# A change to a kernel

A Trainium2 kernel in Tile for eight cores. Each change is traced through the code before it is run; then its result is given, and at the end why.

## The inputs

From the reference program:

~~~python
kernel_name = 'mk_adaln_d1_jaxref_r4_ba4b26'
~~~

The reference program's inputs, by name, type and shape, before any split over the cores:

~~~text
L0_attn_inputs: bfloat16 [8, 1024, 256]
L0_attn_w_in: bfloat16 [768, 256]
L0_attn_w_out: bfloat16 [256, 256]
L0_attn_b_out: bfloat16 [256]
L0_ffn_W_r: bfloat16 [256, 256]
L0_ffn_W_k: bfloat16 [256, 256]
L0_ffn_W_v: bfloat16 [256, 256]
L0_ffn_mu_r: bfloat16 [256]
L0_ffn_mu_k: bfloat16 [256]
L0_c: bfloat16 [8, 256]
L0_wmod: bfloat16 [256, 1536]
~~~

## The kernel

This version passes the check below. Parts that the changes do not touch are left out, as marked.

~~~python
import concourse.bass as bass
import concourse.tile as tile
from concourse import mybir
from concourse.libnrt import ArmIdentity, get_dma_mask_from_physical, logical_to_physical_core_id
BF = mybir.dt.bfloat16
F32 = mybir.dt.float32
ALU = mybir.AluOpType
ACT = mybir.ActivationFunctionType
AX = ("core_a", "core_b", "hbm")
NB = 8
H, HD = 16, 16
EPS = 1e-5
def input_shard_spec():
    return {"L0_attn_inputs": (AX, None, None), "L0_c": (AX, None)}
def _target(arm):
    base = arm.logical - arm.logical % 8
    phys = logical_to_physical_core_id(base)
    return phys, ArmIdentity(phys, n=128).pa
def kernel(tc, ins, outs):
    nc = tc.nc
    x_d, w_in_d, w_out_d, b_out_d = (ins[k] for k in ("L0_attn_inputs", "L0_attn_w_in", "L0_attn_w_out", "L0_attn_b_out"))
    wr_d, wk_d, wv_d = ins["L0_ffn_W_r"], ins["L0_ffn_W_k"], ins["L0_ffn_W_v"]
    mur_d, muk_d, c_d, wmod_d = ins["L0_ffn_mu_r"], ins["L0_ffn_mu_k"], ins["L0_c"], ins["L0_wmod"]
    out_d = outs[0]
    RING = 2
    DVE_RATE, PE_RATE = 0.9, 0.32
    ACCS = 1
    LAG = 4
    import contextlib
    with contextlib.ExitStack() as st:
        cst = st.enter_context(tc.sbuf_pool(name="cst", bufs=1))
        wk = st.enter_context(tc.sbuf_pool(name="wk", bufs=8))
        pp = st.enter_context(tc.sbuf_pool(name="pp", bufs=LAG + 4))
        ps_s = st.enter_context(tc.psum_pool(name="ps_s", bufs=RING))
        ps_a = st.enter_context(tc.psum_pool(name="ps_a", bufs=ACCS))
        ps_m = st.enter_context(tc.psum_pool(name="ps_m", bufs=8 - ACCS - 2 * RING))
        st.enter_context(tc.manual_schedule())
        xs = cst.tile([128, NB, 256], BF, name="xs")
        xv = x_d[0, :, :].rearrange("(b p) d -> p b d", p=128)
        win = cst.tile([128, 6, 256], BF, name="win")
        wiv = w_in_d[:, :].rearrange("(k p) d -> p k d", p=128)
        wmod = cst.tile([128, 2, 1536], BF, name="wmod")
        wmv = wmod_d[:, :].rearrange("(k p) e -> p k e", p=128)
        ccol = cst.tile([128, 2], BF, name="ccol")
        bcol = cst.tile([128, 2], BF, name="bcol")
        mur = cst.tile([128, 2], BF, name="mur")
        muk = cst.tile([128, 2], BF, name="muk")
        wout = cst.tile([128, 2, 256], BF, name="wout")
        wr = cst.tile([128, 2, 256], BF, name="wr")
        wkk = cst.tile([128, 2, 256], BF, name="wkk")
        wv = cst.tile([128, 2, 256], BF, name="wv")
# ... lines 52 to 63 left out
        onesb = cst.tile([128, 512], BF, name="onesb")
        nc.vector.memset(onesb[:], 1.0)
        ident = cst.tile([128, 128], BF, name="ident")
        nc.gpsimd.affine_select(out=ident[:], in_=onesb[:, 0:128], compare_op=ALU.is_equal, fill=0.0, base=0,
                                pattern=[[-1, 128]], channel_multiplier=1)
        neghalf = cst.tile([128, 4], F32, name="neghalf")
        nc.gpsimd.memset(neghalf[:], -0.5)
        hm8 = cst.tile([128, 8], F32, name="hm8")
# ... lines 72 to 76 left out
        hm = cst.tile([128, 4], F32, name="hm")
        nc.vector.tensor_tensor(out=hm[:], in0=hm8[:, 0:4], in1=hm8[:, 4:8], op=ALU.add)
        KT = cst.tile([128, 2, 1024], BF, name="KT")
        QM = cst.tile([128, 2, 2, 4, 128], BF, name="QM")
        QM8 = cst.tile([128, NB - 2, 2, 8, 128], BF, name="QM8")
        V = cst.tile([128, NB, H, HD + 1], BF, name="V")
        h2T = cst.tile([128, 2, 1026], BF, name="h2T")
        xb = cst.tile([128, NB, 256], BF, name="xb")
        y = cst.tile([128, NB, 256], BF, name="y")
        rec = cst.tile([128, NB, H], F32, name="rec")
        recv = cst.tile([128, 8, NB, 256], BF, name="recv")
        flag = cst.tile([1, 16], F32, name="flag")
        flags = cst.tile([1, 8, 16], F32, name="flags")
        flagi = cst.tile([1, 1], mybir.dt.int32, name="flagi")
        def warm(out, n):
            nc.tensor.matmul(out, lhsT=onesb[:, 0:128], rhs=onesb[:, 0:n], start=True, stop=True, skip_group_check=True)
        wu = ps_s.tile([128, 512], F32, name="wu", tag="S")
        for _ in range(6):
            warm(wu[:], 512)
        sil = cst.tile([128, 2, 2], BF, name="sil")
        def mod_col(out, m):
            for k in range(2):
                for s in range(2):
                    nc.tensor.matmul(out, lhsT=wmod[:, k, m * 128:(m + 1) * 128], rhs=sil[:, k, s:s + 1],
                                     start=(k + s == 0), stop=(k + s == 2))
        modT = cst.tile([128, 12], F32, name="modT")
        winT = cst.tile([128, 2, 768], BF, name="winT")
        def ln_stats(src, name):
            st6 = wk.tile([128, 6], F32, name=name + "st", tag=name + "st")
            nc.vector.bn_stats(out=st6[:], in_=src)
            mv = wk.tile([128, 2], F32, name=name + "mv", tag=name + "mv")
            nc.vector.bn_aggr(out=mv[:], in_=st6[:])
            ve = wk.tile([128, 1], F32, name=name + "ve", tag=name + "ve")
            nc.vector.tensor_scalar(out=ve[:], in0=mv[:, 1:2], scalar1=EPS, scalar2=None, op0=ALU.add)
            rs = wk.tile([128, 1], F32, name=name + "rs", tag=name + "rs")
            nc.gpsimd.tensor_tensor(out=rs[:], in0=ve[:], in1=neghalf[:, 0:1], op=ALU.pow)
            return mv[:, 0:1], rs[:]
        mv1 = cst.tile([128, NB, 2], F32, name="mv1")
        ve1 = cst.tile([128, NB], F32, name="ve1")
        rs1 = cst.tile([128, NB], F32, name="rs1")
        def ln1_moments(i):
            st6 = wk.tile([128, 6], F32, name="l1st", tag="l1st")
            nc.vector.bn_stats(out=st6[:], in_=xs[:, i, :])
            nc.vector.bn_aggr(out=mv1[:, i, :], in_=st6[:])
        def ln1_rstd(lo, hi):
            nc.vector.tensor_scalar(out=ve1[:, lo:hi], in0=mv1[:, lo:hi, 1], scalar1=EPS, scalar2=None, op0=ALU.add)
            nc.gpsimd.tensor_tensor(out=rs1[:, lo:hi], in0=ve1[:, lo:hi], in1=neghalf[:, 0:hi - lo], op=ALU.pow)
        def ln_apply(src, mv, rs, name):
            xn = wk.tile([128, 256], BF, name=name + "xn", tag=name + "xn")
            nc.vector.tensor_scalar(out=xn[:], in0=src, scalar1=mv, scalar2=rs, op0=ALU.subtract, op1=ALU.mult)
            return xn
        def to_T(xn, dst, sc, bi, name, act=False):
            pts = [ps_m.tile([128, 2, 128], BF, name=name, tag="m") for _ in range(2 if act else 1)] * (1 if act else 2)
            for k in range(2):
                nc.tensor.transpose(pts[k][:, k, :], xn[:, k * 128:(k + 1) * 128], ident[:])
            for k in range(2):
                if act and k == 0:
                    nc.scalar.activation(out=dst(k), in_=pts[k][:, k, :], func=ACT.Identity, scale=sc[:, k:k + 1], bias=bi[:, k:k + 1])
                else:
                    nc.vector.tensor_scalar(out=dst(k), in0=pts[k][:, k, :], scalar1=sc[:, k:k + 1], scalar2=bi[:, k:k + 1],
                                            op0=ALU.mult, op1=ALU.add)
        def prep(b, early=False):
            xn = []
            for i in (b, b + 1):
                xn.append(ln_apply(xs[:, i, :], mv1[:, i, 0:1], rs1[:, i:i + 1], "l1"))
                if not early and i == b:
                    yield 1, 0.26, 0
            yield 2, 0.64, 0.26
            hT = wk.tile([128, 2, 2, 128], BF, name="hT", tag="hT")
            pts = [ps_m.tile([128, 2, 2, 128], BF, name="phT", tag="m") for _ in range(2 if early else 1)] * (1 if early else 2)
            for k in range(2):
                for i in range(2):
                    nc.tensor.transpose(pts[k][:, k, i, :], xn[i][:, k * 128:(k + 1) * 128], ident[:])
            for k in range(2):
                sc, bi = modT[:, 2 + k:3 + k], modT[:, k:k + 1]
                if early and k == 0:
                    nc.scalar.activation(out=hT[:, k], in_=pts[k][:, k], func=ACT.Identity, scale=sc, bias=bi)
                else:
                    nc.vector.tensor_scalar(out=hT[:, k], in0=pts[k][:, k], scalar1=sc, scalar2=bi, op0=ALU.mult, op1=ALU.add)
            if early:
                yield
            else:
                yield 2, 0, 0.26
            tok = slice(b * 128, (b + 2) * 128)
            qk = []
            for s in range(2):
                pk = ps_m.tile([128, 2, 256], F32, name="pqk", tag="m")
                qk.append(pk)
                for g in range(2):
                    if not early and s + g:
                        yield 1, 0.6 * g, 0.26
                    for k in range(2):
                        nc.tensor.matmul(pk[:, g, :], lhsT=winT[:, k, s * 256 + g * 128:s * 256 + (g + 1) * 128],
                                         rhs=hT[:, k].rearrange("p b q -> p (b q)"), start=(k == 0), stop=(k == 1))
                if s == 0:
                    qT = wk.tile([128, 2, 256], BF, name="qT", tag="qT")
                    nc.vector.tensor_copy(out=qT[:], in_=pk[:])
                elif early:
                    nc.scalar.activation(out=KT[:, :, tok], in_=pk[:], func=ACT.Copy)
                else:
                    nc.vector.tensor_copy(out=KT[:, :, tok], in_=pk[:])
            q4 = qT[:].rearrange("p g (b q) -> p b g q", b=2)
            if early:
                nc.scalar.activation(out=QM[:, b:b + 2, :, 3, :], in_=q4, func=ACT.Copy, scale=hm[:, 3:4])
                for e in range(3):
                    nc.vector.tensor_scalar(out=QM[:, b:b + 2, :, e, :], in0=q4, scalar1=hm[:, e:e + 1], scalar2=None, op0=ALU.mult)
            else:
                for e in range(8):
                    if e % 2 == 0:
                        yield 1, 0.52, 0
                    nc.vector.tensor_scalar(out=QM8[:, b - 2:b, :, e, :], in0=q4, scalar1=hm8[:, e:e + 1], scalar2=None, op0=ALU.mult)
            yield 1, 0, 0.26
            pv = ps_m.tile([128, 2, 256], F32, name="pv", tag="m")
            for i in range(2):
                for k in range(2):
                    nc.tensor.matmul(pv[:, i, :], lhsT=hT[:, k, i, :], rhs=winT[:, k, 512:768], start=(k == 0), stop=(k == 1))
                if i == 0 and not early:
                    yield 1, 0.6, 0.26
            nc.vector.tensor_copy(out=V[:, b:b + 2, :, 0:HD], in_=pv[:].rearrange("p b (h d) -> p b h d", h=H))
        def ln1_late():
            for i in range(4, NB):
                ln1_moments(i)
                yield 1, 0.45, 0
            ln1_rstd(4, NB)
            yield 3, 0, 0
        W = {}
        gates = cst.tile([128, 4], F32, name="gates")
        mus = cst.tile([128, 8], F32, name="mus")
        bbc = cst.tile([128, 256], BF, name="bbc")
        def weights2():
            pm = ps_m.tile([128, 8], F32, name="pmod", tag="m")
# ... lines 208 to 215 left out
            for o, m, f in ((0, 4, 1.0), (2, 10, 0.5)):
                sg = cst.tile([128, 2], F32, name=f"sg{o}")
                nc.vector.tensor_scalar(out=sg[:], in0=modT[:, m:m + 2], scalar1=0.0, scalar2=2.0 * f, op0=ALU.is_ge, op1=ALU.mult)
                ab = cst.tile([128, 2], F32, name=f"ab{o}")
# ... lines 220 to 229 left out
            bg = cst.tile([128, 2], F32, name="bg")
            nc.vector.tensor_tensor(out=bg[:], in0=bcol[:], in1=gates[:, 0:2], op=ALU.mult)
            bls = []
            for k in range(2):
                bl = cst.tile([128, 128], BF, name=f"bl{k}")
# ... lines 235 to 237 left out
            pb = ps_m.tile([128, 256], F32, name="pb", tag="m")
# ... lines 239 to 242 left out
            def tr(src, name):
                pt = ps_m.tile([128, 2, 256], BF, name=name, tag="m")
                for k in range(2):
                    for e in range(2):
                        nc.tensor.transpose(pt[:, k, e * 128:(e + 1) * 128], src[:, e, k * 128:(k + 1) * 128], ident[:])
                return pt
            for src, o, name in ((wout, 0, "woT"), (wv, 2, "wvT")):
                g = cst.tile([128, 2, 256], BF, name=name + "g")
                for e in range(2):
                    nc.vector.tensor_scalar(out=g[:, e, :], in0=src[:, e, :], scalar1=gates[:, o + e:o + e + 1], scalar2=None, op0=ALU.mult)
                yield 1, 0.33, 0.26
                pt = tr(g, name + "p")
                t = cst.tile([128, 2, 256], BF, name=name)
                nc.vector.tensor_copy(out=t[:], in_=pt[:])
                W[name] = t
                yield 1, 0.4, 0
            for src, o, name in ((wkk, 4, "wkT"), (wr, 0, "wrT")):
                pt = tr(src, name + "p")
                W[name] = [cst.tile([128, 2, 256], BF, name=f"{name}{s}") for s in range(2)]
                for s in range(2):
                    for k in range(2):
                        nc.vector.tensor_scalar(out=W[name][s][:, k, :], in0=pt[:, k, :], scalar1=mus[:, o + 2 * s + k:o + 2 * s + k + 1], scalar2=None, op0=ALU.mult)
                yield 1, 1.03, 0.26
        A = {}
        def normalise(i, acc):
            nc.vector.reciprocal(out=rec[:, i, :], in_=acc[:, :, HD])
            A[i] = wk.tile([128, H, HD], BF, name="A", tag="A")
            nc.vector.tensor_tensor(out=A[i][:], in0=acc[:, :, 0:HD], in1=rec[:, i, :].unsqueeze(2).to_broadcast([128, H, HD]), op=ALU.mult)
        def post(i, tail=False):
            gap = 2 if i < 6 else 1
            pt = ps_m.tile([128, 2, 128], BF, name="paT", tag="m")
            Af = A[i][:].rearrange("p h d -> p (h d)")
            for k in range(2):
                nc.tensor.transpose(pt[:, k, :], Af[:, k * 128:(k + 1) * 128], ident[:])
            aT = wk.tile([128, 2, 128], BF, name="aT", tag="aT")
            nc.vector.tensor_copy(out=aT[:], in_=pt[:])
            for b in ([0, 1] if i == 0 else [i + 1] if i + 1 < NB else []):
                nc.gpsimd.tensor_tensor(out=xb[:, b, :], in0=xs[:, b, :], in1=bbc[:], op=ALU.add)
            yield gap, 0.34, 0.26
            po = ps_m.tile([128, 256], F32, name="po", tag="m")
            for k in range(2):
                nc.tensor.matmul(po[:], lhsT=aT[:, k, :], rhs=W["woT"][:, k, :], start=(k == 0), stop=(k == 1))
            x1 = wk.tile([128, 256], BF, name="x1", tag="x1")
            nc.vector.tensor_tensor(out=x1[:], in0=po[:], in1=xb[:, i, :], op=ALU.add)
            if not tail:
                yield 1, 0.5, 0
            stats = ln_stats(x1[:], "l2")
            yield 2, 0.26, 0
            xn = ln_apply(x1[:], *stats, "l2")
            yield gap, 0.5, 0.13
            o = 2 + i * 128
            to_T(xn, lambda k: h2T[:, k, o:o + 128], modT[:, 8:10], modT[:, 6:8], "ph2T", act=tail)
            pk = ps_m.tile([128, 2, 128], F32, name="pfk", tag="m")
            kr = wk.tile([128, 2, 128], BF, name="kr", tag="kr")
            k2 = wk.tile([128, 2, 128], BF, name="k2", tag="k2")
            for d in range(2):
                yield 1 if d else gap, 0.34 * d, 0.26
                n = 0
                for s in range(2):
                    for k in range(2):
                        nc.tensor.matmul(pk[:, d, :], lhsT=W["wkT"][s][:, k, d * 128:(d + 1) * 128], rhs=h2T[:, k, o - s:o - s + 128], start=(n == 0), stop=(n == 3))
                        n += 1
            nc.vector.tensor_scalar(out=kr[:], in0=pk[:], scalar1=0.0, scalar2=None, op0=ALU.max)
            nc.vector.tensor_tensor(out=k2[:], in0=kr[:], in1=kr[:], op=ALU.mult)
            pr = ps_m.tile([128, 256], F32, name="pfr", tag="m")
            n = 0
            for s in range(2):
                yield 1, 0, 0.26
                for k in range(2):
                    nc.tensor.matmul(pr[:], lhsT=h2T[:, k, o - s:o - s + 128], rhs=W["wrT"][s][:, k, :], start=(n == 0), stop=(n == 3))
                    n += 1
            t = wk.tile([128, 256], BF, name="t", tag="t")
            nc.scalar.activation(out=t[:], in_=pr[:], func=ACT.Tanh, scale=0.5)
            yield gap, 0.34, 0.26
            pv = ps_m.tile([128, 256], F32, name="pfv", tag="m")
            for d in range(2):
                nc.tensor.matmul(pv[:], lhsT=k2[:, d, :], rhs=W["wvT"][:, d, :], start=(d == 0), stop=(d == 1))
            u = wk.tile([128, 256], BF, name="u", tag="u")
            nc.vector.scalar_tensor_tensor(out=u[:], in0=t[:], scalar=1.0, in1=pv[:], op0=ALU.add, op1=ALU.mult)
            nc.vector.tensor_tensor(out=y[:, i, :], in0=x1[:], in1=u[:], op=ALU.add)
        ov = out_d[:, :, :].rearrange("r (b p) d -> p r b d", p=128)
        with tc.collective(replica_groups=[list(range(8))], shared_outs=[recv[:], flags[:]], sems=NB + 1) as cc:
            def send(i, cc=cc):
                for arm in tc.SwitchCoreId([mybir.EngineType.Pool, mybir.EngineType.SP], n=128):
                    phys, pa = _target(arm)
                    r = arm.logical % 8
                    if r:
                        cc.remote_dma(recv[:, r, i, :], y[:, i, :], remote_sem=cc.sems[i], pid=pa.pnc, routing_id=pa.rid,
                                      dma_engine_mask=get_dma_mask_from_physical(int(arm), phys))
                    else:
                        if i == 0:
                            cc.wait_entry_barrier(synchronizes=[recv[:]])
                        tot = 0
                        for q in range(int(arm) // 8 * 8, int(arm) // 8 * 8 + 8):
                            if q != int(arm):
                                tot += bin(get_dma_mask_from_physical(q, int(arm))).count("1")
                        cc.wait_inc(cc.sems[i], tot, acquire=[recv[:, 1:8, i, :]])
                        nc.sync.dma_start(out=ov[:, 0, i, :], in_=y[:, i, :])
                        nc.sync.dma_start(out=ov[:, 1:8, i, :], in_=recv[:, 1:8, i, :])
            ext = cst.tile([128, 4], F32, name="ext")
            def extremes(part):
                r = rec[:, 0:NB - 1, :] if part == 0 else rec[:, NB - 1, :]
                r = r.rearrange("p b h -> p (b h)") if part == 0 else r
                nc.vector.tensor_reduce(out=ext[:, part:part + 1], in_=r, op=ALU.max, axis=mybir.AxisListType.X)
                nc.vector.tensor_reduce(out=ext[:, 2 + part:3 + part], in_=r, op=ALU.min, axis=mybir.AxisListType.X)
            def tell():
                extremes(1)
                low = wk.tile([128, 2], F32, name="low", tag="low")
                nc.vector.tensor_scalar(out=low[:], in0=ext[:, 2:4], scalar1=1e-25, scalar2=None, op0=ALU.is_lt)
                bad = wk.tile([128, 2], BF, name="bad", tag="bad")
                nc.vector.scalar_tensor_tensor(out=bad[:], in0=ext[:, 0:2], scalar=1e25, in1=low[:], op0=ALU.is_gt, op1=ALU.add)
                yield 1, 0.1, 0.1
                pf = ps_m.tile([1, 16], F32, name="pflag", tag="m")
                for k in range(2):
                    nc.tensor.matmul(pf[:], lhsT=bad[:, k:k + 1], rhs=onesb[:, 0:16], start=(k == 0), stop=(k == 1))
                nc.vector.tensor_copy(out=flag[:], in_=pf[:])
                cc.remote_dma_broadcast_einops(flags[:], flag[:], remote_sem=cc.sems[NB], repeat="R p f -> S p R f")
            units = [(i, j, g) for i in range(NB) for j in [i] + list(range(i)) for g in range(2)]
            N = len(units)
            first_of = {i: min(n for n, x in enumerate(units) if x[0] == i) for i in range(NB)}
            last_of = {i: max(n for n, x in enumerate(units) if x[0] == i) for i in range(NB)}
            acc = {}
            pend = {}
            def scores(n, whole=False):
                i, j, g = units[n]
                S = ps_s.tile([128, 2, 4, 128], F32, name="S", tag="S")
                for t in range(2):
                    b = 64 * t
                    if i < 2:
                        nc.tensor.matmul(S[:, t], lhsT=KT[b:b + 64, g, j * 128:(j + 1) * 128], rhs=QM[b:b + 64, i, g],
                                         start=True, stop=True, tile_position=(b, 0))
                    elif whole:
                        nc.tensor.matmul(S[:, t], lhsT=KT[:, g, j * 128:(j + 1) * 128], rhs=QM8[:, i - 2, g, 4 * t:4 * t + 4],
                                         start=True, stop=True)
                    else:
                        nc.tensor.matmul(S[:, t], lhsT=KT[b:b + 64, g, j * 128:(j + 1) * 128], rhs=QM8[b:b + 64, i - 2, g, 4 * t:4 * t + 4],
                                         start=True, stop=True, tile_position=(b, 0))
                P = pp.tile([128, 8, 128], BF, name="P", tag="P")
                nc.scalar.activation(out=P[:], in_=S[:].rearrange("p t e q -> p (t e) q"), func=ACT.Exp)
                if j == i:
                    nc.gpsimd.affine_select(out=P[:], in_=P[:], compare_op=ALU.is_ge, fill=0.0, base=0,
                                            pattern=[[0, 8], [1, 128]], channel_multiplier=-1)
                pend[n] = P
            def values(n):
                i, j, g = units[n]
                P = pend.pop(n)
                if n == first_of[i]:
                    acc[i] = ps_a.tile([128, H, HD + 1], F32, name="acc", tag="acc")
                for e in range(8):
                    h = g * 8 + e
                    nc.tensor.matmul(acc[i][:, h, :], lhsT=P[:, e, :], rhs=V[:, j, h, :],
                                     start=(n == first_of[i] and e == 0), stop=(n == last_of[i] and e == 7), skip_group_check=True)
                if n == last_of[i]:
                    normalise(i, acc.pop(i))
# ... lines 397 to 399 left out
            th = cst.tile([128, 2], F32, name="th")
            nc.scalar.activation(out=th[:], in_=ccol[:], func=ACT.Tanh, scale=0.5)
            ch = cst.tile([128, 2], F32, name="ch")
            nc.vector.tensor_scalar(out=ch[:], in0=ccol[:], scalar1=0.5, scalar2=None, op0=ALU.mult)
            silf = cst.tile([128, 2], F32, name="silf")
# ... lines 405 to 409 left out
            pT = ps_s.tile([128, 4, 256], BF, name="pwT", tag="S")
# ... lines 411 to 413 left out
            nc.scalar.activation(out=winT[:, :, 0:256].rearrange("p k (e f) -> p e k f", e=2),
                                 in_=pT[:, 0:2, :].rearrange("p e (k f) -> p e k f", k=2), func=ACT.Copy)
            wu = ps_s.tile([128, 512], F32, name="wu", tag="S")
            p01 = prep(0, True)
            next(p01)
            nc.vector.tensor_copy(out=winT[:, :, 256:512].rearrange("p k (e f) -> p e k f", e=2),
                                  in_=pT[:, 2:4, :].rearrange("p e (k f) -> p e k f", k=2))
            pm = ps_m.tile([128, 4], F32, name="pmod", tag="m")
            for m in range(4):
                mod_col(pm[:, m:m + 1], m)
            nc.vector.tensor_copy(out=modT[:, 0:2], in_=pm[:, 0:2])
            nc.vector.tensor_scalar(out=modT[:, 2:4], in0=pm[:, 2:4], scalar1=1.0, scalar2=None, op0=ALU.add)
            next(p01)
            ln1_moments(2)
            ln1_moments(3)
            ln1_rstd(2, 4)
            next(p01)
            pT2 = ps_m.tile([128, 2, 256], BF, name="pwT2", tag="m")
            for e in range(2):
                for k in range(2):
                    nc.tensor.transpose(pT2[:, e, k * 128:(k + 1) * 128], win[:, 4 + e, k * 128:(k + 1) * 128], ident[:])
            scores(0)
            scores(1)
            nc.vector.tensor_copy(out=winT[:, :, 512:768].rearrange("p k (e f) -> p e k f", e=2),
                                  in_=pT2[:].rearrange("p e (k f) -> p e k f", k=2))
            p23 = prep(2)
            next(p23)
            next(p23)
            for _ in p01:
                pass
            class Side:
                def __init__(self, name, gen, at, dve=0.3, pe=0.0):
                    self.name, self.gen, self.at, self.dve, self.pe = name, gen, at, dve, pe
            side = []
            done = {"p0"}
            sends = []
            credit = [1.2, 0.6]
            pe_used = [0]
            todo, hold = [], [0]
            def advance(x, now):
                credit[0] -= x.dve
                credit[1] -= x.pe
                pe_used[0] += x.pe
                try:
                    w, x.dve, x.pe = next(x.gen)
                    x.at = now + w
                except StopIteration:
                    side.remove(x)
                    done.add(x.name)
                    if x.name[0] == "o":
                        sends.append((now + 3, int(x.name[1:])))
            def step(now):
                for x in list(side):
                    if x.at <= now and (x.name[0] != "o" or "w" in done) and (x.name[0] != "p" or x.name == "p2" or "l" in done) and (x.name == "p4" or credit[0] > 0 and (x.pe == 0 or credit[1] > 0)):
                        advance(x, now)
            def flush_sends(now):
                for x in list(sends):
                    if x[0] <= now:
                        send(x[1])
                        sends.remove(x)
            for name, gen, at in (("l", ln1_late(), 3), ("p4", prep(4), 8), ("w", weights2(), 8), ("p6", prep(6), 24)):
                side.append(Side(name, gen, at))
            n = 2
            while n < N + LAG:
                fast = n < 14 or n > 46
                credit[0] = min(credit[0] + (1.3 if fast else DVE_RATE), 1.3)
                credit[1] = min(credit[1] + (0.6 if fast else PE_RATE), 0.6)
                for _ in range({2: 1, 3: 2, 4: 3, 5: 3, 6: 2, 7: 2}.get(n, 0)):
                    next(p23, None)
                if n < N:
                    i = units[n][0]
                    while i > 3 and f"p{i // 2 * 2}" not in done:
                        advance([x for x in side if x.name == f"p{i // 2 * 2}"][0], n)
                if n >= LAG:
                    todo.append(n - LAG)
                if n == N - 6:
                    extremes(0)
                if n == N + LAG - 1:
# ... lines 492 to 494 left out
                else:
                    for _ in range(2 if n < N else 9):
                        if not todo or hold[0] > 0:
                            break
                        m = todo.pop(0)
                        values(m)
                        if m == last_of[units[m][0]]:
                            credit[0] -= 0.5
                            if units[m][0] == NB - 1:
                                side.append(Side("t", tell(), n, 0.2, 0.13))
                            side.append(Side(f"o{units[m][0]}", post(units[m][0], units[m][0] == NB - 1), n + 1, 0.2, 0.13))
                            hold[0] = 1
                pe_used[0] = 0
                step(n)
                if n < N:
                    scores(n, pe_used[0] < 0.2)
                flush_sends(n)
                n += 1
            while side or sends:
                credit[:] = 9.0, 9.0
                step(n)
                flush_sends(n)
                n += 1
            cc.wait_inc(cc.sems[NB], 16, acquire=[flags[:]])
        worst = wk.tile([1, 1], F32, name="worst", tag="worst")
        nc.vector.tensor_reduce(out=worst[:], in_=flags[:].rearrange("p r f -> p (r f)"), op=ALU.max, axis=mybir.AxisListType.X)
        nc.vector.tensor_copy(out=flagi[:], in_=worst[:])
        unsafe = nc.values_load(flagi[:], min_val=0, max_val=4096)
        with tc.If(unsafe != 0):
            later = cst.tile([128, 128], BF, name="later")
# ... lines 525 to 527 left out
            own = cst.tile([128, H], BF, name="own")
            nc.vector.tensor_tensor(out=own[:], in0=ident[:, 0:H], in1=ident[:, H:2 * H], op=ALU.add)
            nm = cst.tile([128, 128], BF, name="nm")
            nc.vector.memset(nm[:], 0.0)
            Q01 = cst.tile([128, 2, 2, 8, 128], BF, name="Q01")
# ... lines 533 to 536 left out
            with tc.collective(replica_groups=[list(range(8))], shared_outs=[recv[:]], sems=NB) as cc2:
                for i in range(NB):
                    q8 = Q01[:, i] if i < 2 else QM8[:, i - 2]
                    negm = wk.tile([128, H], F32, name="negm", tag="negm")
                    n_keys = (i + 1) * 128
                    for h in range(H):
                        S = ps_s.tile([128, 1024], F32, name="Sq", tag="S")
# ... lines 544 to 550 left out
                    pt = ps_m.tile([128, 128], BF, name="pnm", tag="m")
                    nc.tensor.transpose(pt[:], nm[:], ident[:])
                    nmT = wk.tile([128, 128], BF, name="nmT", tag="nmT", bufs=1)
                    nc.vector.tensor_copy(out=nmT[:], in_=pt[:])
                    nmx = wk.tile([128, H, 128], BF, name="nmx", tag="nmx", bufs=1)
                    nc.vector.tensor_tensor(out=nmx[:], in0=nmT[:].unsqueeze(1).to_broadcast([128, H, 128]),
                                            in1=own[:].unsqueeze(2).to_broadcast([128, H, 128]), op=ALU.mult)
                    a = ps_a.tile([128, H, HD + 1], F32, name="acc", tag="acc")
                    mine = [n for n, x in enumerate(units) if x[0] == i]
                    for n in mine:
                        _, j, g = units[n]
                        S = ps_s.tile([128, 2, 4, 128], F32, name="S", tag="S")
# ... lines 563 to 565 left out
                        P = pp.tile([128, 8, 128], BF, name="P", tag="P")
# ... lines 567 to 581 left out
~~~

## The check

Each version is built for the chip and then run in the instruction-level simulator with its race detector on. The run must end, and the outputs must be finite and agree with the reference within bounds. A version can fail by a data race, a semaphore race, a deadlock, NaN or inf, wrong values, a read of memory that it has not written, or a refusal by the build. The simulator fills memory that was never written with NaN and refuses most reads of bytes that still belong to an earlier tile. Tile gives a tile its slot at its first write; tiles of one tag take their slots in the order in which the code first writes them, while other ready work may be reordered; a deadlock over slots is found when the kernel is built.

## Change 1, to the kernel above

~~~diff
--- before.py
+++ after.py
@@ -29,7 +29,7 @@
     import contextlib
     with contextlib.ExitStack() as st:
         cst = st.enter_context(tc.sbuf_pool(name="cst", bufs=1))
-        wk = st.enter_context(tc.sbuf_pool(name="wk", bufs=8))
+        wk = st.enter_context(tc.sbuf_pool(name="wk", bufs=5))
         pp = st.enter_context(tc.sbuf_pool(name="pp", bufs=LAG + 4))
         ps_s = st.enter_context(tc.psum_pool(name="ps_s", bufs=RING))
         ps_a = st.enter_context(tc.psum_pool(name="ps_a", bufs=ACCS))
@@ -168,18 +168,24 @@
                     for k in range(2):
                         nc.tensor.matmul(pk[:, g, :], lhsT=winT[:, k, s * 256 + g * 128:s * 256 + (g + 1) * 128],
                                          rhs=hT[:, k].rearrange("p b q -> p (b q)"), start=(k == 0), stop=(k == 1))
-                if s == 0:
+                if s == 0 and early:
+                    qT = wk.tile([128, 2, 256], BF, name="qT", tag="qT")
+                    nc.scalar.activation(out=qT[:], in_=pk[:], func=ACT.Copy)
+                elif s == 0:
                     qT = wk.tile([128, 2, 256], BF, name="qT", tag="qT")
                     nc.vector.tensor_copy(out=qT[:], in_=pk[:])
                 elif early:
-                    nc.scalar.activation(out=KT[:, :, tok], in_=pk[:], func=ACT.Copy)
+                    nc.vector.tensor_copy(out=KT[:, :, tok], in_=pk[:])
                 else:
                     nc.vector.tensor_copy(out=KT[:, :, tok], in_=pk[:])
             q4 = qT[:].rearrange("p g (b q) -> p b g q", b=2)
             if early:
-                nc.scalar.activation(out=QM[:, b:b + 2, :, 3, :], in_=q4, func=ACT.Copy, scale=hm[:, 3:4])
-                for e in range(3):
-                    nc.vector.tensor_scalar(out=QM[:, b:b + 2, :, e, :], in0=q4, scalar1=hm[:, e:e + 1], scalar2=None, op0=ALU.mult)
+                for i in range(2):
+                    nc.scalar.activation(out=QM[:, i, :, 3, :], in_=q4[:, i], func=ACT.Copy, scale=hm[:, 3:4])
+                    for e in range(3):
+                        nc.vector.tensor_scalar(out=QM[:, i, :, e, :], in0=q4[:, i], scalar1=hm[:, e:e + 1], scalar2=None, op0=ALU.mult)
+                    if i == 0:
+                        yield
             else:
                 for e in range(8):
                     if e % 2 == 0:
@@ -256,67 +262,126 @@
                 nc.vector.tensor_copy(out=t[:], in_=pt[:])
                 W[name] = t
                 yield 1, 0.4, 0
-            for src, o, name in ((wkk, 4, "wkT"), (wr, 0, "wrT")):
+            for src, name in ((wkk, "wkT"), (wr, "wrT")):
                 pt = tr(src, name + "p")
-                W[name] = [cst.tile([128, 2, 256], BF, name=f"{name}{s}") for s in range(2)]
-                for s in range(2):
+                W[name] = cst.tile([128, 2, 256], BF, name=name)
+                nc.vector.tensor_copy(out=W[name][:], in_=pt[:])
+                yield 0, 0.33, 0.26
+            for o, name in ((4, "wkT"), (0, "wrT")):
+                W[name + "s"] = [cst.tile([128, 2, 256], BF, name=f"{name}{q}") for q in range(2)]
+        def weights3():
+            for o, name in ((4, "wkT"), (0, "wrT")):
+                for q in range(2):
                     for k in range(2):
-                        nc.vector.tensor_scalar(out=W[name][s][:, k, :], in0=pt[:, k, :], scalar1=mus[:, o + 2 * s + k:o + 2 * s + k + 1], scalar2=None, op0=ALU.mult)
-                yield 1, 1.03, 0.26
+                        nc.gpsimd.tensor_scalar(out=W[name + "s"][q][:, k, :], in0=W[name][:, k, :], scalar1=mus[:, o + 2 * q + k:o + 2 * q + k + 1], scalar2=None, op0=ALU.mult)
+                        yield 1, 0, 0
         A = {}
-        def normalise(i, acc):
-            nc.vector.reciprocal(out=rec[:, i, :], in_=acc[:, :, HD])
-            A[i] = wk.tile([128, H, HD], BF, name="A", tag="A")
-            nc.vector.tensor_tensor(out=A[i][:], in0=acc[:, :, 0:HD], in1=rec[:, i, :].unsqueeze(2).to_broadcast([128, H, HD]), op=ALU.mult)
-        def post(i, tail=False):
-            gap = 2 if i < 6 else 1
+        def normalise(i, acc, h0=0, h1=H):
+            if i not in A:
+                A[i] = cst.tile([128, H, HD], BF, name=f"A{i}")
+            nc.vector.reciprocal(out=rec[:, i, h0:h1], in_=acc[:, :, HD])
+            nc.vector.tensor_tensor(out=A[i][:, h0:h1], in0=acc[:, :, 0:HD], in1=rec[:, i, h0:h1].unsqueeze(2).to_broadcast([128, h1 - h0, HD]), op=ALU.mult)
+        def next_xb(i):
+            for b in ([0, 1] if i == 0 else [i + 1] if i + 1 < NB else []):
+                nc.gpsimd.tensor_tensor(out=xb[:, b, :], in0=xs[:, b, :], in1=bbc[:], op=ALU.add)
+        def post(i):
             pt = ps_m.tile([128, 2, 128], BF, name="paT", tag="m")
             Af = A[i][:].rearrange("p h d -> p (h d)")
             for k in range(2):
                 nc.tensor.transpose(pt[:, k, :], Af[:, k * 128:(k + 1) * 128], ident[:])
             aT = wk.tile([128, 2, 128], BF, name="aT", tag="aT")
             nc.vector.tensor_copy(out=aT[:], in_=pt[:])
-            for b in ([0, 1] if i == 0 else [i + 1] if i + 1 < NB else []):
-                nc.gpsimd.tensor_tensor(out=xb[:, b, :], in0=xs[:, b, :], in1=bbc[:], op=ALU.add)
-            yield gap, 0.34, 0.26
+            next_xb(i)
+            yield 0, 0.9, 0.26
             po = ps_m.tile([128, 256], F32, name="po", tag="m")
             for k in range(2):
                 nc.tensor.matmul(po[:], lhsT=aT[:, k, :], rhs=W["woT"][:, k, :], start=(k == 0), stop=(k == 1))
             x1 = wk.tile([128, 256], BF, name="x1", tag="x1")
             nc.vector.tensor_tensor(out=x1[:], in0=po[:], in1=xb[:, i, :], op=ALU.add)
-            if not tail:
-                yield 1, 0.5, 0
             stats = ln_stats(x1[:], "l2")
             yield 2, 0.26, 0
             xn = ln_apply(x1[:], *stats, "l2")
-            yield gap, 0.5, 0.13
+            yield 0, 0.5, 0.13
             o = 2 + i * 128
-            to_T(xn, lambda k: h2T[:, k, o:o + 128], modT[:, 8:10], modT[:, 6:8], "ph2T", act=tail)
+            to_T(xn, lambda k: h2T[:, k, o:o + 128], modT[:, 8:10], modT[:, 6:8], "ph2T")
+            now, prev = h2T[:, :, o:o + 128], h2T[:, :, o - 1:o + 127]
+            d = wk.tile([128, 2, 128], BF, name="d", tag="d")
+            nc.gpsimd.tensor_tensor(out=d[:], in0=now, in1=prev, op=ALU.subtract)
+            yield 2, 0.8, 0
+            xk = wk.tile([128, 2, 128], BF, name="xk", tag="xk")
+            xr = wk.tile([128, 2, 128], BF, name="xr", tag="xr")
+            for t, c in ((xk, 4), (xr, 0)):
+                for k in range(2):
+                    nc.vector.scalar_tensor_tensor(out=t[:, k, :], in0=d[:, k, :], scalar=mus[:, c + k:c + k + 1], in1=prev[:, k, :], op0=ALU.mult, op1=ALU.add)
+            yield 0, 0.55, 0.26
             pk = ps_m.tile([128, 2, 128], F32, name="pfk", tag="m")
+            for e in range(2):
+                for k in range(2):
+                    nc.tensor.matmul(pk[:, e, :], lhsT=W["wkT"][:, k, e * 128:(e + 1) * 128], rhs=xk[:, k, :], start=(k == 0), stop=(k == 1))
             kr = wk.tile([128, 2, 128], BF, name="kr", tag="kr")
             k2 = wk.tile([128, 2, 128], BF, name="k2", tag="k2")
-            for d in range(2):
-                yield 1 if d else gap, 0.34 * d, 0.26
-                n = 0
-                for s in range(2):
-                    for k in range(2):
-                        nc.tensor.matmul(pk[:, d, :], lhsT=W["wkT"][s][:, k, d * 128:(d + 1) * 128], rhs=h2T[:, k, o - s:o - s + 128], start=(n == 0), stop=(n == 3))
-                        n += 1
             nc.vector.tensor_scalar(out=kr[:], in0=pk[:], scalar1=0.0, scalar2=None, op0=ALU.max)
             nc.vector.tensor_tensor(out=k2[:], in0=kr[:], in1=kr[:], op=ALU.mult)
+            yield 0, 0, 0.26
+            pr = ps_m.tile([128, 256], F32, name="pfr", tag="m")
+            for k in range(2):
+                nc.tensor.matmul(pr[:], lhsT=xr[:, k, :], rhs=W["wrT"][:, k, :], start=(k == 0), stop=(k == 1))
+            t = wk.tile([128, 256], BF, name="t", tag="t")
+            nc.scalar.activation(out=t[:], in_=pr[:], func=ACT.Tanh, scale=0.5)
+            tanhs[0] += 1
+            yield 0, 0.34, 0.26
+            pv = ps_m.tile([128, 256], F32, name="pfv", tag="m")
+            for e in range(2):
+                nc.tensor.matmul(pv[:], lhsT=k2[:, e, :], rhs=W["wvT"][:, e, :], start=(e == 0), stop=(e == 1))
+            u = wk.tile([128, 256], BF, name="u", tag="u")
+            nc.vector.scalar_tensor_tensor(out=u[:], in0=t[:], scalar=1.0, in1=pv[:], op0=ALU.add, op1=ALU.mult)
+            nc.gpsimd.tensor_tensor(out=y[:, i, :], in0=x1[:], in1=u[:], op=ALU.add)
+        tanhs = [0]
+        aT7 = cst.tile([128, 2, 128], BF, name="aT7")
+        def turn7(k):
+            pt = ps_m.tile([128, 128], BF, name="paT", tag="m")
+            nc.tensor.transpose(pt[:], A[NB - 1][:].rearrange("p h d -> p (h d)")[:, k * 128:(k + 1) * 128], ident[:])
+            nc.vector.tensor_copy(out=aT7[:, k, :], in_=pt[:])
+        def last_post(tell):
+            i, o = NB - 1, 2 + (NB - 1) * 128
+            wu = ps_s.tile([128, 512], F32, name="wu", tag="S")
+            def hot(*ns):
+                for n in ns:
+                    warm(wu[:, 0:n], n)
+            hot(512, 256)
+            turn7(1)
+            tell()
+            hot(512)
+            po = ps_m.tile([128, 256], F32, name="po", tag="m")
+            for k in range(2):
+                nc.tensor.matmul(po[:], lhsT=aT7[:, k, :], rhs=W["woT"][:, k, :], start=(k == 0), stop=(k == 1))
+            x1 = wk.tile([128, 256], BF, name="x1", tag="x1")
+            nc.vector.tensor_tensor(out=x1[:], in0=po[:], in1=xb[:, i, :], op=ALU.add)
+            xn = ln_apply(x1[:], *ln_stats(x1[:], "l2"), "l2")
+            hot(512, 512, 512, 512, 512)
+            to_T(xn, lambda k: h2T[:, k, o:o + 128], modT[:, 8:10], modT[:, 6:8], "ph2T", act=True)
+            hot(512)
+            pks = [ps_m.tile([128, 128], F32, name="pfk", tag="m") for _ in range(2)]
+            kr = wk.tile([128, 2, 128], BF, name="kr", tag="kr")
+            k2 = wk.tile([128, 2, 128], BF, name="k2", tag="k2")
+            for e in range(2):
+                for n, (k, q) in enumerate(((0, 0), (0, 1), (1, 0), (1, 1)) if e else ((1, 0), (1, 1), (0, 0), (0, 1))):
+                    nc.tensor.matmul(pks[e][:], lhsT=W["wkTs"][q][:, k, e * 128:(e + 1) * 128], rhs=h2T[:, k, o - q:o - q + 128], start=(n == 0), stop=(n == 3))
+            nc.vector.tensor_scalar(out=kr[:, 0, :], in0=pks[0][:], scalar1=0.0, scalar2=None, op0=ALU.max)
+            nc.scalar.activation(out=kr[:, 1, :], in_=pks[1][:], func=ACT.Relu)
+            for e in range(2):
+                nc.vector.tensor_tensor(out=k2[:, e, :], in0=kr[:, e, :], in1=kr[:, e, :], op=ALU.mult)
             pr = ps_m.tile([128, 256], F32, name="pfr", tag="m")
             n = 0
-            for s in range(2):
-                yield 1, 0, 0.26
-                for k in range(2):
-                    nc.tensor.matmul(pr[:], lhsT=h2T[:, k, o - s:o - s + 128], rhs=W["wrT"][s][:, k, :], start=(n == 0), stop=(n == 3))
+            for q in range(2):
+                for k in range(2):
+                    nc.tensor.matmul(pr[:], lhsT=h2T[:, k, o - q:o - q + 128], rhs=W["wrTs"][q][:, k, :], start=(n == 0), stop=(n == 3))
                     n += 1
             t = wk.tile([128, 256], BF, name="t", tag="t")
             nc.scalar.activation(out=t[:], in_=pr[:], func=ACT.Tanh, scale=0.5)
-            yield gap, 0.34, 0.26
             pv = ps_m.tile([128, 256], F32, name="pfv", tag="m")
-            for d in range(2):
-                nc.tensor.matmul(pv[:], lhsT=k2[:, d, :], rhs=W["wvT"][:, d, :], start=(d == 0), stop=(d == 1))
+            for e in range(2):
+                nc.tensor.matmul(pv[:], lhsT=k2[:, e, :], rhs=W["wvT"][:, e, :], start=(e == 0), stop=(e == 1))
             u = wk.tile([128, 256], BF, name="u", tag="u")
             nc.vector.scalar_tensor_tensor(out=u[:], in0=t[:], scalar=1.0, in1=pv[:], op0=ALU.add, op1=ALU.mult)
             nc.vector.tensor_tensor(out=y[:, i, :], in0=x1[:], in1=u[:], op=ALU.add)
@@ -351,16 +416,18 @@
                 nc.vector.tensor_scalar(out=low[:], in0=ext[:, 2:4], scalar1=1e-25, scalar2=None, op0=ALU.is_lt)
                 bad = wk.tile([128, 2], BF, name="bad", tag="bad")
                 nc.vector.scalar_tensor_tensor(out=bad[:], in0=ext[:, 0:2], scalar=1e25, in1=low[:], op0=ALU.is_gt, op1=ALU.add)
-                yield 1, 0.1, 0.1
+                yield
                 pf = ps_m.tile([1, 16], F32, name="pflag", tag="m")
                 for k in range(2):
                     nc.tensor.matmul(pf[:], lhsT=bad[:, k:k + 1], rhs=onesb[:, 0:16], start=(k == 0), stop=(k == 1))
                 nc.vector.tensor_copy(out=flag[:], in_=pf[:])
                 cc.remote_dma_broadcast_einops(flags[:], flag[:], remote_sem=cc.sems[NB], repeat="R p f -> S p R f")
-            units = [(i, j, g) for i in range(NB) for j in [i] + list(range(i)) for g in range(2)]
+            units = [(i, j, g) for i in range(NB - 1) for j in [i] + list(range(i)) for g in range(2)]
+            units += [(NB - 1, j, g) for g in range(2) for j in [NB - 1] + list(range(NB - 1))]
             N = len(units)
-            first_of = {i: min(n for n, x in enumerate(units) if x[0] == i) for i in range(NB)}
-            last_of = {i: max(n for n, x in enumerate(units) if x[0] == i) for i in range(NB)}
+            run = [(i, g if i == NB - 1 else 0) for i, j, g in units]
+            starts = {n for n in range(N) if n == 0 or run[n - 1] != run[n]}
+            ends = {n for n in range(N) if n == N - 1 or run[n + 1] != run[n]}
             acc = {}
             pend = {}
             def scores(n, whole=False):
@@ -386,14 +453,15 @@
             def values(n):
                 i, j, g = units[n]
                 P = pend.pop(n)
-                if n == first_of[i]:
-                    acc[i] = ps_a.tile([128, H, HD + 1], F32, name="acc", tag="acc")
+                half = i == NB - 1
+                first, last = n in starts, n in ends
+                if first:
+                    acc[0] = ps_a.tile([128, 8 if half else H, HD + 1], F32, name="acc", tag="acc")
                 for e in range(8):
-                    h = g * 8 + e
-                    nc.tensor.matmul(acc[i][:, h, :], lhsT=P[:, e, :], rhs=V[:, j, h, :],
-                                     start=(n == first_of[i] and e == 0), stop=(n == last_of[i] and e == 7), skip_group_check=True)
-                if n == last_of[i]:
-                    normalise(i, acc.pop(i))
+                    nc.tensor.matmul(acc[0][:, e if half else g * 8 + e, :], lhsT=P[:, e, :], rhs=V[:, j, g * 8 + e, :],
+                                     start=(first and e == 0), stop=(last and e == 7), skip_group_check=True)
+                if last:
+                    normalise(i, acc[0], *((g * 8, g * 8 + 8) if half else ()))
             ln1_moments(0)
             ln1_moments(1)
             ln1_rstd(0, 2)
@@ -416,13 +484,13 @@
             wu = ps_s.tile([128, 512], F32, name="wu", tag="S")
             p01 = prep(0, True)
             next(p01)
-            nc.vector.tensor_copy(out=winT[:, :, 256:512].rearrange("p k (e f) -> p e k f", e=2),
-                                  in_=pT[:, 2:4, :].rearrange("p e (k f) -> p e k f", k=2))
             pm = ps_m.tile([128, 4], F32, name="pmod", tag="m")
             for m in range(4):
                 mod_col(pm[:, m:m + 1], m)
             nc.vector.tensor_copy(out=modT[:, 0:2], in_=pm[:, 0:2])
             nc.vector.tensor_scalar(out=modT[:, 2:4], in0=pm[:, 2:4], scalar1=1.0, scalar2=None, op0=ALU.add)
+            nc.vector.tensor_copy(out=winT[:, :, 256:512].rearrange("p k (e f) -> p e k f", e=2),
+                                  in_=pT[:, 2:4, :].rearrange("p e (k f) -> p e k f", k=2))
             next(p01)
             ln1_moments(2)
             ln1_moments(3)
@@ -432,28 +500,29 @@
             for e in range(2):
                 for k in range(2):
                     nc.tensor.transpose(pT2[:, e, k * 128:(k + 1) * 128], win[:, 4 + e, k * 128:(k + 1) * 128], ident[:])
+            nc.scalar.activation(out=winT[:, :, 512:768].rearrange("p k (e f) -> p e k f", e=2),
+                                 in_=pT2[:].rearrange("p e (k f) -> p e k f", k=2), func=ACT.Copy)
             scores(0)
             scores(1)
-            nc.vector.tensor_copy(out=winT[:, :, 512:768].rearrange("p k (e f) -> p e k f", e=2),
-                                  in_=pT2[:].rearrange("p e (k f) -> p e k f", k=2))
+            next(p01)
             p23 = prep(2)
             next(p23)
             next(p23)
             for _ in p01:
                 pass
+            EXP, S_ROW, S_ALL, PV, HOP = 0.904, 0.39, 0.55, 0.2, 0.2
             class Side:
-                def __init__(self, name, gen, at, dve=0.3, pe=0.0):
-                    self.name, self.gen, self.at, self.dve, self.pe = name, gen, at, dve, pe
-            side = []
-            done = {"p0"}
-            sends = []
-            credit = [1.2, 0.6]
-            pe_used = [0]
+                def __init__(self, name, gen, at, ready=0.0, dve=0.3, pe=0.0):
+                    self.name, self.gen, self.at, self.ready, self.dve, self.pe = name, gen, at, ready, dve, pe
+            done, sends, side = {"p2"}, [], []
             todo, hold = [], [0]
+            t_pe, t_dve, used = [0.5], [1.5], [0.0]
+            ends_at = {-1: 0.0, 0: EXP, 1: 2 * EXP}
             def advance(x, now):
-                credit[0] -= x.dve
-                credit[1] -= x.pe
-                pe_used[0] += x.pe
+                t_pe[0] = (max(t_pe[0], x.ready) if x.pe else t_pe[0]) + x.pe
+                used[0] += x.pe
+                t_dve[0] = max(t_dve[0], t_pe[0]) + x.dve
+                x.ready = t_dve[0] + HOP
                 try:
                     w, x.dve, x.pe = next(x.gen)
                     x.at = now + w
@@ -461,23 +530,32 @@
                     side.remove(x)
                     done.add(x.name)
                     if x.name[0] == "o":
-                        sends.append((now + 3, int(x.name[1:])))
+                        sends.append((now + 4, int(x.name[1:])))
+            def allowed(x, now):
+                if x.at > now or x.name[0] == "o" and "w" not in done or x.name[0] in "pw" and "l" not in done:
+                    return False
+                if x.name[0] == "o" and [z for z in side if z.name[0] == "o"].index(x) > 2:
+                    return False
+                if x.pe == 0:
+                    return t_dve[0] <= t_pe[0] + 0.9
+                return t_dve[0] <= t_pe[0] + 1.5 and max(t_pe[0], x.ready) + x.pe + S_ROW <= ends_at[now - 1] - 0.05
             def step(now):
-                for x in list(side):
-                    if x.at <= now and (x.name[0] != "o" or "w" in done) and (x.name[0] != "p" or x.name == "p2" or "l" in done) and (x.name == "p4" or credit[0] > 0 and (x.pe == 0 or credit[1] > 0)):
-                        advance(x, now)
+                again = True
+                while again:
+                    again = False
+                    for x in list(side):
+                        if allowed(x, now):
+                            advance(x, now)
+                            again = True
             def flush_sends(now):
                 for x in list(sends):
                     if x[0] <= now:
                         send(x[1])
                         sends.remove(x)
-            for name, gen, at in (("l", ln1_late(), 3), ("p4", prep(4), 8), ("w", weights2(), 8), ("p6", prep(6), 24)):
+            for name, gen, at in (("l", ln1_late(), 7), ("p4", prep(4), 8), ("w", weights2(), 14), ("p6", prep(6), 24), ("v", weights3(), 54)):
                 side.append(Side(name, gen, at))
             n = 2
             while n < N + LAG:
-                fast = n < 14 or n > 46
-                credit[0] = min(credit[0] + (1.3 if fast else DVE_RATE), 1.3)
-                credit[1] = min(credit[1] + (0.6 if fast else PE_RATE), 0.6)
                 for _ in range({2: 1, 3: 2, 4: 3, 5: 3, 6: 2, 7: 2}.get(n, 0)):
                     next(p23, None)
                 if n < N:
@@ -488,7 +566,7 @@
                     todo.append(n - LAG)
                 if n == N - 6:
                     extremes(0)
-                if n == N + LAG - 1:
+                if n == N:
                     hold[0] = 0
                 if hold[0] > 0:
                     hold[0] -= 1
@@ -498,23 +576,31 @@
                             break
                         m = todo.pop(0)
                         values(m)
-                        if m == last_of[units[m][0]]:
-                            credit[0] -= 0.5
-                            if units[m][0] == NB - 1:
-                                side.append(Side("t", tell(), n, 0.2, 0.13))
-                            side.append(Side(f"o{units[m][0]}", post(units[m][0], units[m][0] == NB - 1), n + 1, 0.2, 0.13))
+                        t_pe[0] += PV
+                        if m in ends and m < N - 1:
+                            t_dve[0] = max(t_dve[0], t_pe[0]) + 0.7
+                            i, g = run[m]
+                            if i < NB - 1:
+                                side.append(Side(f"o{i}", post(i), n, t_dve[0] + HOP, 0.2, 0.13))
                             hold[0] = 1
-                pe_used[0] = 0
-                step(n)
+                if n == N - 2:
+                    turn7(0)
+                used[0] = tanhs[0] = 0
                 if n < N:
-                    scores(n, pe_used[0] < 0.2)
+                    step(n)
+                    whole = used[0] < 0.2 and t_pe[0] + S_ALL <= ends_at[n - 1]
+                    scores(n, whole)
+                    t_pe[0] = max(t_pe[0], ends_at[n - 2]) + (S_ALL if whole else S_ROW)
+                    ends_at[n] = max(ends_at[n - 1], t_pe[0] + 0.05) + EXP + 0.264 * tanhs[0]
                 flush_sends(n)
                 n += 1
-            while side or sends:
-                credit[:] = 9.0, 9.0
-                step(n)
-                flush_sends(n)
-                n += 1
+            while side:
+                advance(side[0], n)
+            flush_sends(n + 9)
+            teller = tell()
+            next(teller)
+            last_post(lambda: next(teller, None))
+            send(NB - 1)
             cc.wait_inc(cc.sems[NB], 16, acquire=[flags[:]])
         worst = wk.tile([1, 1], F32, name="worst", tag="worst")
         nc.vector.tensor_reduce(out=worst[:], in_=flags[:].rearrange("p r f -> p (r f)"), op=ALU.max, axis=mybir.AxisListType.X)
~~~

### Trace

1. Hunks, in order.
- `wk` pool: `bufs` 8 to 5.
- Early `prep`: `qT` is evacuated by ScalarE and `KT` by VectorE. QM is built per block `i`, with a new bare `yield` after block 0.
- `weights2`: unscaled `W["wkT"]`, `W["wrT"]`; tiles for `wkTs`, `wrTs` are made at its end. New `weights3` fills them on GpSimd.
- `normalise` takes a head range; `A[i]` moves to `cst`.
- `post` uses `d`, `xk`, `xr`; the `y` add moves to GpSimd. New `turn7`, `last_post`, `aT7`, with warm matmuls into a `ps_s` tile.
- `tell`: bare `yield`. `units`: the last row becomes g-major, with `run`, `starts`, `ends`. `values` uses `acc[0]`, 8 heads wide for row 7.
- Startup: the `winT` copies move. `Side`, `allowed` and `step` follow a time model.
- Tail: drain, `tell`, `last_post`, `send(NB - 1)`.

2. Early prep. Is a QM block read before it is written? The `p01` calls go: #1 both `ln_apply`; #2 transposes and `hT`; #3 qk matmuls, `qT`, `KT` and QM block 0. `scores(0)` and `scores(1)` are units (0,0,0) and (0,0,1), so they read only `QM[:, 0]`. The next `next(p01)` writes block 1, and `scores(2)` (i=1) comes in the loop after it. `b` is 0, so `QM[:, i]` addresses the old blocks; `q4[:, i]` is [128,2,128], as is `QM[:, i, :, e, :]`. `for _ in p01` then writes V before `values(0)` at n=4. Closed.

3. Moved `winT` copies. Columns 256:512 are first read by `p01` call #3, and the copy now sits before call #2. `pT` has the S tag, so its slot must come free before the S tiles need it: its last reader is emitted ahead of `scores(0)`. Columns 512:768 are written by ScalarE before any `pv` matmul. Both engines may read PSUM. Closed.

4. `p23` count. A non-early prep has yields 1, 2, 3, then 3 in qk, 4 in QM8, then 1 and 1: 12, so 13 calls finish it. Calls made: 2 + 1+2+3+3+2+2 = 15 available. Before `scores(6)`, the first i=2 unit, 2+1+2+3+3+2 = 13 are spent. QM8 block 0 is complete after call 11. Closed.

5. Can `prep(4)` read `mv1` too early? `l` starts at n=7. `t_dve` starts at 1.5 while `t_pe` gains at least 0.39 a unit, so `t_dve <= t_pe + 0.9` holds by then. Moments go at 7, 8, 9, 10, `ln1_rstd` at 11, and the end at 14. `allowed` holds `p` and `w` for `"l" in done`. The forced advance of `p4` happens at n=20 (2+4+6+8). Closed.

6. Can `v` at n=54 run before `w`? `allowed` does not check this. The budget: in steady state `t_pe` after scores is about `ends_at[n-1]` - 1.26, plus PV 0.2, plus 0.26 and 0.39, which is below the end minus 0.05, so one PE stage fits per unit. `w` starts at 14 with about ten visible stages, and 40 units are available. Some `weights2` lines are left out; the printed stages fit with a wide margin. `wkTs` tiles exist once `w` ends, and `while side` finishes `v` before `last_post` reads them. GpSimd operands there are all SBUF. Closed on printed lines.

7. Can `post(i+1)` overtake `post(i)` and read `h2T[:, :, o-1]` unwritten? Posts are contiguous in `side`. At an equal stage they share `pe` and `dve`; the later one has a later or equal `at` and a later `ready`, since `t_dve` only grows. If the earlier one is refused, nothing advances between it and its neighbour, so the neighbour is refused too. No overtaking; column 897 for row 7 is written by `post(6)` (770+127), drained first. For i=0, column 1 was read before the change too; its initial write is in left-out lines, untouched.

8. Arithmetic: the old sum was `mus[o+k]`·now + `mus[o+2+k]`·prev. The new is `d`·`mus[c+k]` + prev, the same when the pair sums to one, as a token-shift mix does. The fill of `mus` is in left-out lines of `weights2`; the layout (r at 0, k at 4) matches in all three uses.

9. Row 7 halves. Units 56 to 63 are g=0, 64 to 71 g=1; N=72. m=55 is taken at n=59, hold 1 skips n=60, and n=61 takes two: caught up. m=63 is taken at n=67, so `A[7]` heads 0-7 exist when `turn7(0)` runs at n=70, columns 0:128 exactly. n=68 skips, n=69 takes two; n=75 takes m=71. `acc` is [128,8,17], index `e`, while V uses `g * 8 + e`. `start` appears once per run, so one first matmul clears the bank, and the others find clear bits and overwrite, then accumulate, as the Trainium skill's PSUM page describes. The single `ps_a` slot: `normalise` reads precede the next tile. `extremes(0)` at n=66 follows row 6's `normalise` at 59; `extremes(1)` runs after the loop.

10. Slots with `bufs=5`. `index(x) > 2` caps live posts at three; `x1` is the longest lived, so three at most. `A`, which could queue up behind `w`, now has one `cst` tile per row. l1xn has two per prep, and the preps are separated in time (p23 over by n=7, p4 by 20, p6 from 24). No cycle.

11. PSUM: `ps_m` has 8-1-4 = 3 banks. Each new `post` stage allocates and evacuates before it yields; `prep` holds one tile across a yield. In `last_post`: two ph2T, then two pfk, then pfr, each with its evacuation emitted ahead of its third successor. ScalarE and VectorE read separate tiles `pks[1]` and `pks[0]`, so separate banks. `wu` takes an S slot after scores end, is written only by TensorE, and nobody reads it. No suspicion remains.

12. Sends. `y` is written by GpSimd and then read by DMA; the dependency is by tile access. Late posts give `n + 4`, below `n + 9`, so all are flushed; `tell` broadcasts, then `send(7)`. `send(0)` with the entry barrier still precedes the broadcast. Semaphore indices and totals are unchanged.

13. Fallback: partly left out; `normalise(i, a)` and `post(i)` remain callable, and `mine` replaces nothing removed in the printed lines.

14. Weighing. No fault is found. The riskiest new access is `prev` in `post(i+1)`, closed by the ordered scan over `side` with equal-stage conditions; next is `turn7(0)`, closed by m=63 at n=67. The residual doubt lies in left-out lines of `weights2` and the fallback. The forecast is a pass.

15. Correction to step 4: the calls sum to 2+13 = 15, and 13 are needed; the surplus is absorbed by `next(p23, None)`.

Verdict before the run: it passes the check (chance of passing: 80 in 100).

### Result

The version passed the check.

## Why change 1 passed

A near version deadlocked:

~~~text
concourse.bass_interp.DeadlockException: Deadlock detected!
Tile x1_1332 (needed by I-1333, InstTensorTensor from kernel.py::300) is waiting for a slot of tag 'x1' (without tag= or offset=, a tile's tag is its name) of pool 'wk' (bufs=5); all of that tag's slots are held by x1_1019, x1_1047, x1_1073, x1_1099, x1_1125.
Tile pfr_1399 (needed by I-1400, InstMatmult from kernel.py::328) is waiting for a slot of tag 'm' of pool 'ps_m' (bufs=3); all of that tag's slots are held by pfk_1355, pfk_1364, po_1329.
If the tiles on a line above must be live at the same time, raise bufs= for their tag or give some of them another tag.
[cut]
~~~

From that version to this one:

~~~diff
--- before.py
+++ after.py
@@ -534,4 +534,6 @@
             def allowed(x, now):
                 if x.at > now or x.name[0] == "o" and "w" not in done or x.name[0] in "pw" and "l" not in done:
+                    return False
+                if x.name[0] == "o" and [z for z in side if z.name[0] == "o"].index(x) > 2:
                     return False
                 if x.pe == 0:
~~~

The easiest place to break is the `wk` pool at `bufs=5`. In `post`, `x1` is written early and last read by the closing `y[:, i, :]` add, so each post past its first yield holds one `x1` slot across its later yields.

In this version `index(x) > 2` in `allowed` refuses any post beyond the first three in `side`. At most three `x1` tiles are then live during the loop. The drain, `while side: advance(side[0], n)`, finishes the front post before the next one starts or goes on, so it does not add to them. `last_post` runs after the drain and needs one.

The near version lacks those two lines. Its message shows a sixth `x1`, `x1_1332`, waiting while five earlier ones hold every slot. The instruction that would free the oldest, its post's last add, likely stands later in the emitted order, behind work that needs the blocked one. The second line fits that: `pfr_1399` waits while `po_1329`, likely the input of the blocked `x1_1332` add, and two `pfk` tiles hold the three `ps_m` slots. The rule comes from the message and from Tile's slot order: more tiles of one tag that must be live at the same time than `bufs` closes a cycle. The build finds it, so no program reaches a chip.

The trace in hindsight. The forecast was right. Step 10 decided it: "`index(x) > 2` caps live posts at three; `x1` is the longest lived, so three at most", against five slots. The near version's message confirms that this limit matters.

Step 4 holds: its "1, 2, 3" numbers the first three yields, one between the two `ln_apply` calls, one before the transposes and one after `hT`; with 3, 4, 1 and 1 more that is 12 yields and 13 calls. Its "2+1+2+3+3+2 = 13" is right.

Steps 6, 8 and 13 rested partly on left-out lines; step 6 also estimated the `w` pace rather than running the model. Its "about ten visible stages" is false: the printed lines of `weights2` show six yields, so seven stages, which leaves its margin wider on those lines. The result settles these doubts for the checked run; the fallback branch being exercised is not shown.

To carry over. When a change lowers a pool's `bufs` and also lets several generators advance in a greedy schedule, count how many generators can hold the longest-lived tag at once, and find the line that caps that count at or below `bufs`.
